# A change to a kernel

A Trainium2 kernel in raw Bass. Each change is traced through the code before it is run; then its result is given, and at the end why.

## The inputs

From the reference program:

~~~python
kernel_name = 'mk_gnn_preln_d4_gnn_r16_e0aee0'
~~~

The reference program's inputs, by name, type and shape:

~~~text
x: float32 [6250, 16]
src: int32 [206250]
dst: int32 [206250]
edge_attr_16: float32 [206250, 16]
edge_attr_6: float32 [206250, 6]
L0_gnn_W_gcn: float32 [16, 48]
L0_gnn_W1: float32 [48, 32]
L0_gnn_b1: float32 [32]
L0_gnn_W2: float32 [32, 16]
L0_gnn_b2: float32 [16]
L1_gnn_W1: float32 [6, 64]
L1_gnn_b1: float32 [64]
L1_gnn_W2: float32 [64, 256]
L1_gnn_b2: float32 [256]
L1_gnn_bias: float32 [16]
L1_gnn_gamma: float32 [16]
L1_gnn_beta: float32 [16]
L2_gnn_W1: float32 [64, 32]
L2_gnn_b1: float32 [64]
L2_gnn_W2: float32 [16, 64]
L2_gnn_b2: float32 [16]
L3_gnn_W_msg: float32 [16, 256]
L3_gnn_b_msg: float32 [256]
L3_gnn_W_attn: float32 [16, 256]
L3_gnn_b_attn: float32 [256]
~~~

## The kernel

This version passes the check below. Parts that the changes do not touch are left out, as marked.

~~~python
from contextlib import ExitStack
import concourse.bass as bass
from concourse import mybir
from concourse.alu_op_type import AluOpType as ALU
F32 = mybir.dt.float32
BF16 = mybir.dt.bfloat16
F16 = mybir.dt.float16
I32 = mybir.dt.int32
ACT = mybir.ActivationFunctionType
AX = mybir.AxisListType
P = 128
N = 6250
C = -(-N // P)
NP = C * P
E = 206250
L = -(-E // P)
D = 16
J = 26
NB = L // J
QB = 4
LQ = 440
NQ = P * LQ
NBQ = LQ // QB
EQ = P * L // 4
RW = 32
# ... lines 26 to 28 left out
T2 = 18
# ... lines 30 to 35 left out
NBLK = 8
GW = 4
NPIECE = 3
GP = 3
JP = J - GP * GW
# ... lines 41 to 45 left out
    def do(self, ins):
        ins.then_inc(self.sem, 1)
        self.n += 1
        return self.n
    def wait(self, n):
        self.eng.wait_ge(self.sem, self.base + n)
    def sync(self):
        self.eng.wait_ge(self.sem, self.base + self.n)
    def to(self, ins):
        self.do(ins)
        self.sync()
# ... lines 57 to 64 left out
def gnn_kernel(nc, a, out):
    ctx = ExitStack()
    def sb(name, shape, dt=F32, c=ctx):
        return c.enter_context(nc.sbuf_tensor(name, shape, dt))
# ... lines 69 to 74 left out
    tab = [dram(f"tab{k}", ((NP, NP, NP, 2 * NP)[k], (D, 2 * D, T2, 2 * D)[k])) for k in range(4)]
# ... lines 76 to 85 left out
    with ctx:
        ident = sb("ident", [P, P])
# ... lines 88 to 95 left out
        same = sb("same", [P, L])
# ... lines 97 to 100 left out
        edges_of = sb("edges_of", [P, LQ], I32)
        void = sb("void", [P, LQ, 4])
        void_src = sb("void_src", [P, LQ, 4], I32)
# ... lines 104 to 107 left out
        src_lo = sb("src_lo", [P, L])
        src_hi = sb("src_hi", [P, L])
# ... lines 110 to 119 left out
        through = sb("through", [P, P])
# ... lines 121 to 123 left out
        srci = sb("srci", [P, L], I32)
# ... lines 125 to 165 left out
        class At:
            def __init__(self, k, i=None):
                self.k, self.i, self.b = k, i, k % 2
            def of(self, per, more):
                return self.k * per + more if self.i is None else self.i * (2 * per) + (self.k * per + more)
            def half(self, per, more):
                return self.k // 2 * per + more if self.i is None else self.i * per + (self.k // 2 * per + more)
            def cols(self, size=J, more=0):
                return bass.ds(self.of(size, more), size)
            def plus(self, d):
                return At(self.k + d, self.i)
        def walk(e, n, step, ch=None, per=0, head=0, tail=2):
            for k in range(head):
                step(At(k))
            with e.Fori(0, (n - head - tail) // 2) as i:
                if ch:
                    ch.loop(i, 2 * per)
                step(At(head, i))
                step(At(head + 1, i))
            if ch:
                ch.end((n - head - tail) // 2)
            for k in range(n - tail, n):
                step(At(k))
# ... lines 189 to 191 left out
        c, sbl, psl, seml = stage("prep")
# ... lines 193 to 474 left out
        def turn_wait(e, s, value):
            e.wait_ge(s, value)
            e.sem_inc(s_turns, 1)
        def indices(idx, b):
            return bass.IndirectOffsetOnAxis(ap=idx[:, b:b + 1], axis=0)
# ... lines 480 to 529 left out
        c, sbl, psl, seml = stage("gcn")
# ... lines 531 to 605 left out
                    def ahead(at, g):
                        mask(at, g)
                        nxt, g = (at, g + 2) if g + 2 < GP else (at.plus(1), g + 2 - GP)
                        if nxt.k < NB:
                            chosen(nxt, g)
# ... lines 611 to 714 left out
        c, sbl, psl, seml = stage("gcn_nodes")
        with c:
            G = 7
# ... lines 718 to 789 left out
        c, sbl, psl, seml = stage("nnconv")
# ... lines 791 to 795 left out
        JN = J - GN * GW
        NG = -(-J // 4)
        with c:
# ... lines 799 to 823 left out
            with nc.Block() as block:
# ... lines 825 to 865 left out
                def _(e):
                    def gather(at):
# ... lines 868 to 871 left out
                        for j in range(JN):
                            e.indirect_dma_start(out=got[at.b][:, j, :], out_offset=None, in_=tab[1],
                                                 in_offset=indices(idx[at.b], j)).then_inc(s_got[at.b], 16)
                    walk(e, NB, gather, head=2)
                @block.tensor
                def _(e):
# ... lines 878 to 888 left out
                    def matrices(at, g):
                        rounds = -(-min(2 * g + 2, JJ) * P // WT)
                        turn_wait(e, s_relu, at.of(2 * QT, 2 * rounds + 2))
                        turn_wait(e, s_msg, at.of(NG, g + 1))
                        to = pw[(at.b * NG + g) % 2]
                        for j in range(2 * g, min(2 * g + 2, JJ)):
                            mm = [e.matmul(to[:, t * 512 + (j - 2 * g) * 256:t * 512 + (j - 2 * g + 1) * 256],
                                           tT[at.b][t * H1:(t + 1) * H1, j * P:(j + 1) * P], W2[t * H1:(t + 1) * H1, :],
                                           start=True, stop=True) for t in range(2)]
                        for t in range(2):
                            mm[t].then_inc(s_edge[t], 1)
                    def summed(at, g):
# ... lines 901 to 903 left out
                        for n in range(NC):
                            for part in range(NPIECE):
                                mm = e.matmul(pacc[:, :],
# ... lines 907 to 910 left out
                    def picked(at, g):
# ... lines 912 to 914 left out
                        for j in range(GW):
                            at_col = q * GW * 2 * D + j * 2 * D
                            mm = e.matmul(psel[:, at_col:at_col + 2 * D], held[q][:, j * P:(j + 1) * P], pick2[:, :],
                                          start=True, stop=True)
                        mm.then_inc(s_sel, 1)
                    def step(at):
                        nxt = at.plus(1)
# ... lines 922 to 942 left out
                def _(e):
# ... lines 944 to 958 left out
                    def step(at):
# ... lines 960 to 974 left out
                def _(e):
# ... lines 976 to 999 left out
                    def ahead(at, g):
                        mask(at, g)
                        if at.k < NB - 1:
                            chosen(at.plus(1), g)
# ... lines 1004 to 1020 left out
                    def step(at):
# ... lines 1022 to 1044 left out
        c, sbl, psl, seml = stage("bn")
# ... lines 1046 to 1091 left out
        c, sbl, psl, seml = stage("quads")
        with c:
# ... lines 1094 to 1116 left out
            with nc.Block() as block:
# ... lines 1118 to 1131 left out
                def _(e):
                    e.iota(edge_i[:, :], pattern=[[4, LQ]], base=0, channel_multiplier=4 * LQ).then_inc(s_pool, 1)
                    e.iota(lane_i[:, :], pattern=[[0, 1]], base=0, channel_multiplier=LQ).then_inc(s_pool, 1)
                    e.wait_ge(s_zd, 32)
                    e.wait_ge(s_row, 1)
                    for q in range(C):
                        e.indirect_dma_start(out=quad_rows, out_offset=indices(first_quad, q), in_=row[:, q, :],
                                             in_offset=None, bounds_check=NQ - 1, oob_is_err=False).then_inc(s_put, 16)
                @block.tensor
                def _(e):
# ... lines 1142 to 1146 left out
                    e.transpose(pe[0:3, 0:P], ends[:, :], ident[:, :]).then_inc(s_thr, 1)
                    e.wait_ge(s_sh, 1)
                    e.transpose(pc[:, 0:3], shifted[:, :], ident[0:3, 0:3]).then_inc(s_back, 1)
# ... lines 1150 to 1244 left out
        c, sbl, psl, seml = stage("sheaf")
        H2 = 64
        JH = J // 2
        NR = 4
        PAIR = 64
        HH = NHI // 2
        QS = LQ // NB
        QR = LQ - NB * QS
        with c:
            line_at = [sbl(f"line_at{b}", [P, QS], I32) for b in range(2)]
            line = [sbl(f"line{b}", [P, QS, 4, RW]) for b in range(2)]
            rest_at = sbl("rest_at", [P, QR], I32)
            rest = sbl("rest", [P, QR, 4, RW])
# ... lines 1258 to 1262 left out
            idx = [sbl(f"idx{b}", [P, J], I32) for b in range(2)]
# ... lines 1264 to 1268 left out
            got = [sbl(f"got{b}", [P, J, PAIR]) for b in range(2)]
# ... lines 1270 to 1283 left out
            run = [sbl(f"run{b}", [P, J, D]) for b in range(2)]
            from_src = sbl("from_src", [P, C, D])
            banks = ExitStack()
            lows = [sb(f"sheaf_lows{q}", [P, JH, P], BF16, banks) for q in range(2)]
            hot_lo = sb("sheaf_hot_lo", [P, JH, P], BF16, banks)
            wide = [[sb(f"sheaf_wide{b}{q}", [P, NPIECE, JH, P], BF16, banks) for q in range(2)] for b in range(2)]
            hot_hi = [sb(f"sheaf_hot_hi{q}", [P, NHI], BF16, banks) for q in range(NR)]
            pg, pv, pacc = ([ps(f"sheaf_{n}{q}", [P, 512], banks) for q in range(2)] for n in ("g", "v", "acc"))
# ... lines 1292 to 1301 stand in the diff
            s_got = (s_got_l, s_got_r)
            start_rows = starts.rearrange("(p l) f -> p l f", p=P)
# ... lines 1304 to 1306 left out
            JA = 2 * parts[0][1]
            with nc.Block() as block:
                @block.sync
                def _(e):
# ... lines 1311 to 1320 left out
                    e.dma_start(b2.rearrange("k (n f) -> k n f", f=D),
                                a["L2_gnn_b2"][:, None, :].to_broadcast([1, 2 * JH, D])).then_inc(s_w, 16)
# ... lines 1323 to 1333 stand in the diff
                            turn_wait(e, s_begT, at.of(1, 4))
                            load_begun(at.plus(5))
# ... lines 1336 to 1341 left out
                    for part in range(NPIECE):
                        e.dma_start(b2_rows[part:part + 1, :], b2_parts[:, part, :]).then_inc(s_w, 16)
# ... lines 1344 to 1353 stand in the diff
                @block.gpsimd
# ... lines 1355 to 1397 stand in the diff
                    e.sem_inc(s_acc, NR)
                    def turned(at, g):
                        q = (at.b * NG + g) % 2
                        turn_wait(e, s_gTc, at.of(NG, g + 1))
                        e.transpose(pg[q][:, 0:P], got[at.b][:, 2 * g:2 * g + 2, :].rearrange("p t f -> p (t f)"),
                                    ident[:, :]).then_inc(s_gT, 1)
# ... lines 1404 to 1411 left out
                    def vectors(at, g):
                        q = (at.b * NG + g) % 2
                        turn_wait(e, s_zc, at.of(NG, g + 3))
                        for j in range(2):
# ... lines 1416 to 1420 left out
                            mm = e.matmul(pv[half][:, col * 2 * D:(col + 1) * 2 * D],
                                          zT[q][:, j * P:(j + 1) * P], W2[:, :],
                                          start=False, stop=False, skip_group_check=True)
                        mm.then_inc(s_used, 1)
                    def phase(at, part, sums=()):
                        groups = range(*parts[part])
                        steps, sums = len(groups) + 2, list(sums)
                        if part == 0:
                            turn_wait(e, s_held, at.of(1, 1))
                        n = 16 * (JA, J - JA)[part]
                        turn_wait(e, s_got[part][at.b], at.half(n, n))
# ... lines 1432 to 1437 left out
                    def add(at, j):
                        half, col = divmod(j, JH)
                        if col == 0:
                            turn_wait(e, s_wide, at.of(2, half + 1))
                        turn_wait(e, s_hot, at.of(J, j + 1))
                        for part in range(NPIECE):
                            for k in range(2):
                                mm = e.matmul(pacc[k][:, 0:HH], wide[at.b][half][:, part, col, :],
                                              hot_hi[(at.b * J + j) % NR][:, k * HH:(k + 1) * HH],
                                              start=False, stop=False, skip_group_check=True)
                        mm.then_inc(s_acc, 1)
                    def step(at):
# ... lines 1450 to 1464 left out
                def _(e):
# ... lines 1466 to 1468 left out
                    def low_digits(at, half):
                        if at.k > 0:
                            e.wait_ge(s_lo, at.of(2, half - 1))
                        e.copy(lows[half][:, :, :],
                               src_lo[:, bass.ds(at.of(J, half * JH), JH)][:, :, None].to_broadcast([P, JH, P])).then_inc(s_lows, 1)
# ... lines 1474 to 1498 left out
                    def begins(at):
                        e.wait_ge(s_begun[at.b], at.half(16, 16))
                        if at.k > 0:
                            e.wait_ge(s_scan, at.of(1, 0))
                            e.copy(begunT[at.b][:, :, 0], heldT[1 - at.b][:, :, J]).then_inc(s_begT_part, 1)
                        e.copy(same_h[:, :, 1:], same[:, None, at.cols()].to_broadcast([P, T2, J])).then_inc(s_begT_part, 1)
                        e.copy(begunT[at.b][:, :, 1:], begun[at.b].rearrange("p j f -> p f j")).then_inc(s_begT, 1)
                    def held(at):
                        e.wait_ge(s_scan, at.of(1, 1))
                        e.copy(got[at.b][:, :, T2:2 * T2], heldT[at.b][:, :, 1:].rearrange("p f j -> p j f")).then_inc(s_held, 1)
                    def runs_of(at):
                        if at.k > 0:
                            e.wait_ge(s_run, at.of(1, 0))
                        e.copy(same_r[:, :, 1:], same[:, None, at.cols()].to_broadcast([P, D, J])).then_inc(s_same, 1)
                    def put_out(at):
                        e.wait_ge(s_run, at.of(1, 1))
                        e.wait_ge(s_kept[at.b], at.half(1, 1))
                        e.copy(run[at.b][:, :, :], runT[at.b][:, :, 1:].rearrange("p f j -> p j f")).then_inc(s_out, 1)
                    def step(at):
# ... lines 1518 to 1537 left out
                def _(e):
# ... lines 1539 to 1551 left out
                    for c0 in range(0, L, NHI):
                        cols = slice(c0, min(c0 + NHI, L))
                        digit = number_i[:, 0:cols.stop - c0]
                        ch.to(e.tensor_scalar(digit, srci[:, cols], NLO - 1, None, ALU.bitwise_and))
# ... lines 1556 to 1563 stand in the diff
                        if part < NPIECE - 1:
                            ch.to(e.tensor_tensor(b2[:, :], b2[:, :], b2_parts[:, part, :], ALU.subtract))
                    e.sem_inc(s_parts, 1)
                    two = [P, JH, 2, D]
                    def rows(t):
                        return t.rearrange("p f j -> p (f j)")
                    def hold(at):
                        e.wait_ge(s_begT, at.of(1, 1))
                        e.wait_ge(s_begT_part, at.of(2, 1))
                        if at.k >= 2:
                            e.wait_ge(s_held, at.of(1, -1))
                        ch.do(e.tensor_tensor_scan(rows(heldT[at.b]), rows(same_h), rows(begunT[at.b]), 0.0, ALU.mult, ALU.add))
                        ch.tell(s_scan)
                    def sums(at):
                        e.wait_ge(s_same, at.of(1, 1))
                        if at.k >= 2:
                            e.wait_ge(s_out, at.of(1, -1))
# ... lines 1581 to 1637 left out
                    def half_step(at, half, chosen=True):
                        nxt = at.plus(1)
                        cols = list(range(half * JH, (half + 1) * JH)) if chosen else []
                        if at.k < NB - 1:
                            n = 16 * (JA, J - JA)[half]
                            e.wait_ge(s_got[half][nxt.b], nxt.half(n, n))
                            if cols:
                                choose(at, cols.pop(0))
# ... lines 1646 to 1651 stand in the diff
                                for make in level:
                                    n = ch.do(make())
                                if cols and k % 4 != 3:
                                    choose(at, cols.pop(0))
                                ch.wait(n)
                                if k == n_msg - 1:
                                    e.sem_inc(s_vfree, 1)
                                    if half == 1:
                                        e.sem_inc(s_msg, 1)
                                if k == n_msg:
                                    e.sem_inc(s_lo, 1)
                            e.sem_inc(s_wide, 1)
# ... lines 1664 to 1669 stand in the diff
                        if at.k < NB - 3:
                            hold(at.plus(3))
                    for b in range(2):
                        hold(At(b))
# ... lines 1674 to 1680 stand in the diff
            n7 = NHI // 7
            turn = prod.rearrange("p j t f -> p (j t f)")[:, 0:NHI]
            back = line[0].rearrange("p q n f -> p (q n f)")[0:n7, :].rearrange("p (t n) -> p t n", t=7)
            with nc.Block() as block:
# ... lines 1685 to 1695 left out
                def _(e):
                    e.wait_ge(s_u, 2)
                    for t in range(7):
                        mm = e.transpose(pg[t // 4][0:n7, t % 4 * P:(t % 4 + 1) * P], turn[:, t * n7:(t + 1) * n7], ident[:, :])
                    mm.then_inc(s_t, 1)
# ... lines 1701 to 1709 left out
            s_n, = seml("n")
# ... lines 1711 to 1721 left out
        c, sbl, psl, seml = stage("attn")
        CH = D * D
        E4 = 4 * QB
# ... lines 1725 to 1747 stand in the diff
                @block.sync
                def _(e):
                    e.wait_ge(s_one, 1)
                    for r0 in range(0, P, RW):
                        for t, n in ((Wc[r0:r0 + D, 0:CH], a["L3_gnn_W_attn"]), (Wc[r0:r0 + D, CH:], a["L3_gnn_W_msg"]),
                                     (Wc[r0 + D:r0 + D + 1, 0:CH], a["L3_gnn_b_attn"]),
# ... lines 1754 to 1756 left out
                    def load(at):
                        e.dma_start(line[at.b].rearrange("p q n f -> p q (n f)"), line_rows[:, at.cols(QB), :]).then_inc(s_line[at.b], 16)
                    def load_next(at):
                        turn_wait(e, s_got[at.b], at.half(16 * E4, 16 * E4))
                        turn_wait(e, s_turn, at.of(1, 1))
                        load(at.plus(2))
                    for k in range(2):
# ... lines 1764 to 1776 stand in the diff
                    def sources(at):
                        turn_wait(e, s_line[at.b], at.half(16, 16))
                        if at.k >= 2:
                            turn_wait(e, s_t, at.of(2 * QB, 2 - 2 * QB))
                        ids = line[at.b].bitcast(I32)
                        for q in range(QB):
                            for n in range(4):
                                e.indirect_dma_start(out=got[at.b][:, 4 * q + n, :], out_offset=None, in_=tab[3],
                                                     in_offset=indices(ids[:, q, n, :], D + 2)).then_inc(s_got[at.b], 16)
                    walk(e, NBQ, sources, head=2)
# ... lines 1787 to 1793 stand in the diff
                        for q in range(QB):
                            mm = e.transpose(pturn[:, q * P:(q + 1) * P], line[at.b][:, q, :, :].rearrange("p n f -> p (n f)"),
                                             ident[:, :])
                        mm.then_inc(s_turn, 1)
                    def matrices(at, q, half):
                        if q + half == 0:
                            turn_wait(e, s_ef, at.of(1, 2))
                        turn_wait(e, s_t, at.of(2 * QB, 2 * q + half + 1))
                        for n in range(2):
                            r0 = (2 * half + n) * RW
                            e.matmul(pw[half][:, n * 512:(n + 1) * 512], efT[at.b][r0:r0 + RW, q, :], Wc[r0:r0 + RW, :],
                                     start=True, stop=True).then_inc(s_col[n], 1)
                    def quad_sum(at, q):
# ... lines 1807 to 1823 stand in the diff
                            matrices(At(0), q, half)
                    turned(At(1))
                    walk(e, NBQ, step, head=2)
                    for q in range(QB):
                        quad_sum(At(NBQ - 1), q)
                @block.scalar
                def _(e):
                    e.sem_inc(s_ef, 1)
                    e.sem_inc(s_x, 3)
                    def features(at):
                        e.wait_ge(s_turn, at.of(1, 1))
                        e.copy(efT[at.b].rearrange("p q n -> p (q n)"), pturn[:, :]).then_inc(s_ef, 1)
# ... lines 1836 to 1843 stand in the diff
                            features(at.plus(2))
                    features(At(0))
                    features(At(1))
                    walk(e, NBQ, step)
                @block.vector
                def _(e):
                    ch = Chain(e, s_v)
                    ch.do(e.memset(Wc[:, :], 0.0))
                    ch.do(e.memset(off[:, 0:CH], -BIG))
                    ch.do(e.memset(off[:, CH:], 0.0))
                    ch.do(e.memset(S[1][:, QB - 1, 0:CH], -BIG))
                    ch.do(e.memset(S[1][:, QB - 1, CH:], 0.0))
# ... lines 1856 to 1858 left out
                    def times(at, q, half):
# ... lines 1860 to 1867 stand in the diff
                                        pw[half].rearrange("p (i o) -> p i o", o=D),
                                        got[at.b][:, 2 * n:2 * n + 2, :].rearrange("p n f -> p (n f)")[:, :, None].to_broadcast(
                                            [P, 4 * D, D]),
# ... lines 1871 to 1877 stand in the diff
                            scalar=same_q[:, bass.ds(at.of(QB, q), 1)], in1=pq[q % 2][:, :],
                            op0=ALU.mult, op1=ALU.add).then_inc(s_taken, 1)
                    def a_block(at):
                        Sb, Tb, So = S[at.b], T[at.b], S[1 - at.b]
                        prev, nxt = at.plus(-1), at.plus(1)
                        more, before = at.k < NBQ - 1, at.k > 0
                        def forward(q):
                            return ch.do(e.scalar_tensor_tensor(
                                out=Sb[:, q, 0:CH], in0=So[:, QB - 1, 0:CH] if q == 0 else Sb[:, q - 1, 0:CH],
                                scalar=apart_q[:, bass.ds(at.of(QB, q), 1)], in1=Sb[:, q, 0:CH], op0=ALU.add, op1=ALU.max))
# ... lines 1888 to 1891 left out
                        def ahead(*which):
                            for q, half in which:
                                if more:
                                    times(nxt, q, half)
                        def add(q):
# ... lines 1897 to 1924 stand in the diff
                            ch.do(e.tensor_tensor(to, to, Sb[:, half, None, 0:CH].to_broadcast([P, QB // 2, 4, CH]), ALU.subtract))
                            ch.tell(s_sub)
                        ch.to(e.tensor_tensor(drop[:, :], So[:, QB - 1, 0:CH], Sb[:, 0, 0:CH], ALU.subtract))
# ... lines 1928 to 1940 stand in the diff
                                              So[:, QB - 1, CH:].rearrange("p (t c) -> p t c", t=2),
                                              scale[:, None, :].to_broadcast([P, 2, CH]), ALU.mult))
                        ch.sync()
                    for q in range(QB):
                        for half in range(2):
                            times(At(0), q, half)
                    walk(e, NBQ, a_block, ch, 2 + QB + QB - 1 + 2 + 2 + 1, head=2)
                    for q in range(QB):
                        sums(At(NBQ - 1), q)
                    e.wait_ge(s_taken, NBQ * QB + 2)
                    e.sem_inc(s_state, 1)
            banks.close()
# ... lines 1953 to 1963 left out
            G = 7
# ... lines 1965 to 1968 left out
            s_u, s_pt, s_d, s_ex, s_sh, s_pb, s_own, s_mrg, s_put, s_at0, s_at1, s_done, s_more = seml(
                "u", "pt", "d", "ex", "sh", "pb", "own", "mrg", "put", "at0", "at1", "done", "more")
            s_at = (s_at0, s_at1)
            def of_inputs(t):
                return t.rearrange("p g (i o) -> p g o i", i=D)
            with nc.Block() as block:
                @block.tensor
                def _(e):
                    for k in range(6):
                        e.transpose((pT, pB)[k // 4][:, k % 4 * P:(k % 4 + 1) * P],
                                    last_state[:, k * P:(k + 1) * P], ident[:, :]).then_inc(s_pt, 1)
                    e.wait_ge(s_sh, 1)
                    for k in range(6):
                        e.transpose((pC, pD)[k // 4][:, k % 4 * P:(k % 4 + 1) * P], sh[:, k, :], ident[:, :]).then_inc(s_pb, 1)
                @block.gpsimd
                def _(e):
                    e.indirect_dma_start(out=own[:, :], out_offset=None, in_=states,
                                         in_offset=indices(own_quad, 0)).then_inc(s_own, 16)
                    for k in range(C // G):
                        if k >= 2:
                            e.wait_ge(s_done, k - 1)
                        for g in range(G):
                            e.indirect_dma_start(out=st[k % 2][:, g, :], out_offset=None, in_=states,
                                                 in_offset=indices(last_quad, k * G + g)).then_inc(s_at[k % 2], 16)
                        if k == 1:
                            e.wait_ge(s_mrg, 1)
                            e.indirect_dma_start(out=merged, out_offset=indices(carry_q, 0), in_=row[:, :],
                                                 in_offset=None, bounds_check=NP - 1, oob_is_err=False).then_inc(s_put, 16)
# ... lines 1997 to 2002 left out
                def _(e):
                    e.wait_ge(s_d, 1)
                    e.activation(ea[:, :, :], ea[:, :, :], ACT.Exp).then_inc(s_ex, 1)
                    e.activation(eb[:, :, :], eb[:, :, :], ACT.Exp).then_inc(s_ex, 1)
                    e.wait_ge(s_d, 2)
                    e.activation(e1[:, :], e1[:, :], ACT.Exp).then_inc(s_ex, 1)
                    e.activation(e2[:, :], e2[:, :], ACT.Exp).then_inc(s_ex, 1)
                @block.vector
                def _(e):
# ... lines 2012 to 2058 left out
                    for k in range(C // G):
                        e.wait_ge(s_at[k % 2], 16 * G * (k // 2 + 1))
# ... lines 2061 to 2072 left out
        c, sbl, psl, seml = stage("store")
        s_out, = seml("out")
        with nc.Block() as block:
            @block.sync
            def _(e):
                e.dma_start(out, x[:, :, :]).then_inc(s_out, 16)
                e.wait_ge(s_out, 16)
# ... lines 2080 to 2083 left out
def kernel(**inputs):
# ... lines 2085 to 2087 left out
    got = {k: np.asarray(v) for k, v in inputs.items()}
# ... lines 2089 to 2121 left out
~~~

## The check

Each version is built for the chip and then run in the instruction-level simulator with its race detector on. The run must end, and the outputs must be finite and agree with the reference within bounds. A version can fail by a data race, a semaphore race, a deadlock, NaN or inf, wrong values, a read of memory that it has not written, or a refusal by the build. The simulator fills memory that was never written with NaN and refuses most reads of bytes that still belong to an earlier tile. The race detector takes semaphore waits and drains, with what follows from them, as order. Queue order serves between TensorE's matmuls and transposes, except in the row-tile case below; on another engine it does not order a compute instruction's write after an earlier compute instruction's read, whatever the distance. It also counts as data races, when nothing orders them, two engines on one PSUM bank and 32-partition quadrant, reads included; two matmuls from different row tiles of one tiling mode into one bank and quadrant; and two Pool instructions in which different Q7 cores both read or both write the same 16 partitions, the cores being counted from each operand's start partition. A wait on an engine's compute instruction covers its earlier compute instructions. Most reads of SBUF or PSUM bytes last written under another tensor's name are refused, padding included.

## Change 1, to the kernel above

~~~diff
--- before.py
+++ after.py
@@ -1292,10 +1292,10 @@
             pz = ps("sheaf_z", [P, 1024], banks)
             s_v, s_w, s_one, s_pool, s_parts, s_gT, s_gTc, s_zc, s_used, s_vc, s_vfree, s_hot, s_acc, s_wide, s_lows = seml(
                 "v", "w", "one", "pool", "parts", "gT", "gTc", "zc", "used", "vc", "vfree", "hot", "acc", "wide", "lows")
-            s_lo, s_msg, s_idx, s_held, s_scan, s_begT, s_begT_part, s_run, s_same, s_out = seml(
-                "lo", "msg", "idx", "held", "scan", "begT", "begT_part", "run", "same", "out")
+            s_lo, s_msg, s_held, s_scan, s_begT, s_begT_part, s_run, s_same, s_out = seml(
+                "lo", "msg", "held", "scan", "begT", "begT_part", "run", "same", "out")
             s_z = seml("z_even", "z_odd")
-            s_at, s_rest, s_mk = seml("line_at", "rest", "mk")
+            s_at, s_rest, s_mk, s_ids = seml("line_at", "rest", "mk", "ids")
             s_ln, s_lst = (seml(f"{n}0", f"{n}1") for n in ("ln", "lst"))
             line_rows = quad_lines.rearrange("(p l) f -> p l f", p=P)
             s_begun, s_got_l, s_got_r, s_st, s_kept = (seml(f"{n}0", f"{n}1") for n in ("begun", "got_l", "got_r", "st", "kept"))
@@ -1323,11 +1323,11 @@
                     def load_begun(at):
                         e.dma_start(begun[at.b][:, :, :], start_rows[:, at.cols(), :]).then_inc(s_begun[at.b], 16)
                     def put_lines(at):
-                        turn_wait(e, s_mk, at.of(2, 4))
+                        turn_wait(e, s_mk, at.of(1, 2))
+                        turn_wait(e, s_ids, at.of(1, 2))
                         e.dma_start(line_rows[:, at.cols(QS), :], line[at.b].rearrange("p q n f -> p q (n f)")).then_inc(s_lst[at.b], 16)
                     def step(at):
-                        if at.k > 0:
-                            put_lines(at.plus(-1))
+                        put_lines(at)
                         e.wait_ge(s_out, at.of(1, 1))
                         e.dma_start(run_rows[:, at.cols(), :], run[at.b][:, :, :]).then_inc(s_st[at.b], 16)
                         if at.k < NB - 5:
@@ -1344,10 +1344,10 @@
                     for b in range(3):
                         e.wait_ge(s_begT, b + 1)
                         load_begun(At(b + 2))
-                    e.wait_ge(s_mk, 2)
+                    e.wait_ge(s_mk, 1)
+                    e.wait_ge(s_ids, 1)
                     e.dma_start(line_rows[:, NB * QS:, :], rest.rearrange("p q n f -> p q (n f)")).then_inc(s_w, 16)
                     walk(e, NB, step, head=2, tail=6)
-                    put_lines(At(NB - 1))
                     for b in range(2):
                         e.wait_ge(s_lst[b], 16 * (NB // 2))
                     e.wait_ge(s_w, 16 * (15 + NPIECE + 1))
@@ -1355,43 +1355,37 @@
                 def _(e):
                     e.iota(number_i[:, :], pattern=[[1, NHI]], base=0, channel_multiplier=0).then_inc(s_pool, 1)
                     e.wait_ge(s_one, 1)
-                    def fix(t, cols):
-                        e.tensor_copy(t[:, :, :, D + 1], void[:, cols, :]).then_inc(s_mk, 1)
-                        ids = t.bitcast(I32)[:, :, :, D + 2]
-                        e.tensor_tensor(ids, ids, void_src[:, cols, :], ALU.add).then_inc(s_mk, 1)
+                    def sources(at):
+                        if at.k >= 2:
+                            turn_wait(e, s_msg, at.of(1, -1))
+                        for j in range(J):
+                            e.indirect_dma_start(out=got[at.b][:, j, 0:T2], out_offset=None, in_=tab[2],
+                                                 in_offset=indices(idx[at.b], j)).then_inc(s_got[int(j >= JA)][at.b], 16)
                     def lines(at):
                         if at.k >= 2:
+                            turn_wait(e, s_at, at.of(1, -1))
                             turn_wait(e, s_lst[at.b], at.half(16, 0))
-                        e.tensor_copy(line_at[at.b][:, :], edges_of[:, at.cols(QS)]).then_inc(s_at, 1)
-                        turn_wait(e, s_at, at.of(1, 2))
                         for q in range(QS):
                             e.indirect_dma_start(out=line[at.b][:, q, :, :].rearrange("p n f -> p (n f)"), out_offset=None,
                                                  in_=a["lines"], in_offset=indices(line_at[at.b], q)).then_inc(s_ln[at.b], 16)
-                    def fixed(at):
+                    def sent_to(t, cols):
+                        ids = t.bitcast(I32)[:, :, :, D + 2]
+                        e.tensor_tensor(ids, ids, void_src[:, cols, :], ALU.add).then_inc(s_ids, 1)
+                    def ids_of(at):
                         turn_wait(e, s_ln[at.b], at.half(16 * QS, 16 * QS))
-                        fix(line[at.b], at.cols(QS))
+                        sent_to(line[at.b], at.cols(QS))
                     def step(at):
                         sources(at)
+                        if at.k > 0:
+                            ids_of(at.plus(-1))
                         lines(at)
-                        if at.k > 0:
-                            fixed(at.plus(-1))
-                    def sources(at):
-                        if at.k >= 2:
-                            turn_wait(e, s_msg, at.of(1, -1))
-                        e.tensor_copy(idx[at.b][:, :], srci[:, at.cols()]).then_inc(s_idx, 1)
-                        turn_wait(e, s_idx, at.of(1, 1))
-                        for j in range(J):
-                            e.indirect_dma_start(out=got[at.b][:, j, 0:T2], out_offset=None, in_=tab[2],
-                                                 in_offset=indices(idx[at.b], j)).then_inc(s_got[int(j >= JA)][at.b], 16)
-                    e.tensor_copy(rest_at[:, :], edges_of[:, NB * QS:]).then_inc(s_at, 1)
-                    e.wait_ge(s_at, 1)
                     for q in range(QR):
                         e.indirect_dma_start(out=rest[:, q, :, :].rearrange("p n f -> p (n f)"), out_offset=None,
                                              in_=a["lines"], in_offset=indices(rest_at, q)).then_inc(s_rest, 16)
                     e.wait_ge(s_rest, 16 * QR)
-                    fix(rest, slice(NB * QS, LQ))
+                    sent_to(rest, slice(NB * QS, LQ))
                     walk(e, NB, step, head=2)
-                    fixed(At(NB - 1))
+                    ids_of(At(NB - 1))
                 @block.tensor
                 def _(e):
                     e.wait_ge(s_w, 16 * (15 + NPIECE))
@@ -1556,8 +1550,21 @@
                         ch.to(e.tensor_copy(src_lo[:, cols], digit))
                         ch.to(e.tensor_scalar(digit, srci[:, cols], NLO.bit_length() - 1, None, ALU.arith_shift_right))
                         ch.to(e.tensor_copy(src_hi[:, cols], digit))
+                    for b in range(2):
+                        ch.do(e.tensor_copy(idx[b][:, :], srci[:, b * J:(b + 1) * J]))
+                        ch.do(e.tensor_copy(line_at[b][:, :], edges_of[:, b * QS:(b + 1) * QS]))
+                    ch.to(e.tensor_copy(rest_at[:, :], edges_of[:, NB * QS:]))
                     e.sem_inc(s_one, 1)
                     e.sem_inc(s_vfree, 2)
+                    def fix(t, cols):
+                        e.tensor_copy(t[:, :, :, D + 1], void[:, cols, :]).then_inc(s_mk, 1)
+                    def fixed(at):
+                        e.wait_ge(s_ln[at.b], at.half(16 * QS, 16 * QS))
+                        fix(line[at.b], at.cols(QS))
+                        if at.k < NB - 2:
+                            e.tensor_copy(line_at[at.b][:, :], edges_of[:, at.plus(2).cols(QS)]).then_inc(s_at, 1)
+                    e.wait_ge(s_rest, 16 * QR)
+                    fix(rest, slice(NB * QS, LQ))
                     e.wait_ge(s_w, 16 * 15)
                     for part in range(NPIECE):
                         ch.to(e.tensor_copy(b2_parts[:, part, :], b2[:, :]))
@@ -1646,6 +1653,8 @@
                             e.wait_ge(s_vc, nxt.of(2, half + 3))
                             levels = messages(nxt, half)
                             n_msg = len(levels)
+                            if half == 1 and nxt.k < NB - 2:
+                                levels[0].append(lambda: e.tensor_copy(idx[nxt.b][:, :], srci[:, nxt.plus(2).cols()]))
                             for k, level in enumerate(levels + widened(nxt, half)):
                                 if k == n_msg + 4 and nxt.k >= 2:
                                     e.wait_ge(s_acc, at.of(J, (half + 1) * JH - J + NR))
@@ -1664,6 +1673,7 @@
                         for j in cols:
                             choose(at, j)
                     def step(at):
+                        fixed(at)
                         half_step(at, 0)
                         sums(at)
                         half_step(at, 1)
@@ -1674,7 +1684,7 @@
                     for half in range(2):
                         half_step(At(-1), half, chosen=False)
                     hold(At(2))
-                    walk(e, NB, step, ch, 2 * 28 + 3, head=2, tail=4)
+                    walk(e, NB, step, ch, 2 * 28 + 4, head=2, tail=4)
                     e.wait_ge(s_acc, NB * J + NR)
                     e.wait_ge(s_out, NB)
             s_u, s_t, s_sent, s_from = seml("u", "t", "sent", "from")
@@ -1725,23 +1735,22 @@
         with c:
             banks = ExitStack()
             S = [sbl(f"S{b}", [P, QB, S3]) for b in range(2)]
-            Wc = sb("attn_Wc", [P, 2 * CH], c=banks)
-            off = sb("attn_off", [1, 2 * CH], c=banks)
+            carried, scale, drop = (src_lo[:, c0:c1] for c0, c1 in ((0, 2 * CH), (2 * CH, 3 * CH), (3 * CH, 4 * CH)))
+            off = src_lo[0:1, 4 * CH:6 * CH]
+            Wc = src_hi[:, 0:2 * CH]
+            efT = [src_hi[:, (b + 1) * QB * P:(b + 2) * QB * P].rearrange("p (q n) -> p q n", n=P) for b in range(2)]
             line = [sb(f"attn_line{b}", [P, QB, 4, RW], c=banks) for b in range(2)]
             got = [sb(f"attn_got{b}", [P, E4, 2 * D], c=banks) for b in range(2)]
-            efT = [sb(f"attn_efT{b}", [P, QB, P], c=banks) for b in range(2)]
             T = [sb(f"attn_T{b}", [P, QB, 4, 2 * CH], c=banks) for b in range(2)]
+            X = sb("attn_X", [P, QB, 4, 2 * CH], c=banks)
             two = sb("attn_two", [P, QB, 2, CH], c=banks)
-            drop = sb("attn_drop", [P, CH], c=banks)
-            scale = sb("attn_scale", [P, CH], c=banks)
-            carried = sb("attn_carried", [P, 2 * CH], c=banks)
             pw = [ps(f"attn_w{q}", [P, 1024], banks) for q in range(2)]
             pq = [ps(f"attn_q{q}", [P, 512], banks) for q in range(2)]
             pturn = ps("attn_turn", [P, 512], banks)
             s_w, s_v, s_one, s_turn, s_ef, s_t, s_prod, s_quad, s_taken, s_sub, s_e, s_x, s_state = seml(
                 "w", "v", "one", "turn", "ef", "t", "prod", "quad", "taken", "sub", "e", "x", "state")
             s_col = seml("col_even", "col_odd")
-            s_line, s_got, s_sc = (seml(f"{n}0", f"{n}1") for n in ("line", "got", "sc"))
+            s_line, s_got, s_tops, s_sc = (seml(f"{n}0", f"{n}1") for n in ("line", "got", "tops", "sc"))
             state_rows = states.rearrange("(p l) f -> p l f", p=P)
             halves = (slice(0, QB // 2), slice(QB // 2, QB))
             with nc.Block() as block:
@@ -1764,13 +1773,20 @@
                         load(At(k))
                     for k in range(2):
                         load_next(At(k))
+                    def keep_tops(at):
+                        turn_wait(e, s_sub, at.of(2, 1))
+                        e.dma_start(state_rows[:, at.cols(QB), 0:CH], S[at.b][:, :, 0:CH]).then_inc(s_tops[at.b], 16)
                     def keep(at):
                         if at.k < NBQ - 4:
                             load_next(at.plus(2))
+                        if at.k < NBQ - 1:
+                            keep_tops(at.plus(1))
                         turn_wait(e, s_state, at.of(1, 1))
-                        e.dma_start(state_rows[:, at.cols(QB), :], S[at.b][:, :, :]).then_inc(s_sc[at.b], 16)
+                        e.dma_start(state_rows[:, at.cols(QB), CH:], S[at.b][:, :, CH:]).then_inc(s_sc[at.b], 16)
+                    keep_tops(At(0))
                     walk(e, NBQ, keep, tail=4)
                     for b in range(2):
+                        e.wait_ge(s_tops[b], 16 * (NBQ // 2))
                         e.wait_ge(s_sc[b], 16 * (NBQ // 2))
                 @block.gpsimd
                 def _(e):
@@ -1787,7 +1803,6 @@
                 @block.tensor
                 def _(e):
                     e.wait_ge(s_w, 16 * 5 * (P // RW))
-                    e.sem_inc(s_quad, 2 * QB)
                     def turned(at):
                         turn_wait(e, s_line[at.b], at.half(16, 16))
                         turn_wait(e, s_ef, at.of(1, 1))
@@ -1807,17 +1822,24 @@
                         turn_wait(e, s_prod, at.of(2, q // 2 + 1))
                         turn_wait(e, s_taken, at.of(QB, q + 1))
                         for n in range(4):
-                            mm = e.matmul(pq[q % 2][:, :], ident[:, :], T[at.b][:, q, n, :], start=n == 0, stop=n == 3)
+                            mm = e.matmul(pq[q % 2][:, :], ident[:, :], X[:, q, n, :], start=n == 0, stop=n == 3)
                         mm.then_inc(s_quad, 1)
+                    def quad_matrices(at, q):
+                        if at.k < NBQ:
+                            for half in range(2):
+                                matrices(at, q, half)
+                    def quad_sums(at, half):
+                        if at.k >= 0:
+                            for q in range(QB // 2):
+                                quad_sum(at, QB // 2 * half + q)
                     def step(at):
-                        for q in range(QB):
-                            if at.k > 0:
-                                quad_sum(at.plus(-1), q)
-                            if at.k < NBQ - 1:
-                                for half in range(2):
-                                    matrices(at.plus(1), q, half)
+                        quad_matrices(at.plus(1), 0)
+                        quad_sums(at.plus(-1), 0)
+                        for q in range(1, QB):
+                            quad_matrices(at.plus(1), q)
                         if at.k < NBQ - 2:
                             turned(at.plus(2))
+                        quad_sums(at.plus(-1), 1)
                     turned(At(0))
                     for q in range(QB):
                         for half in range(2):
@@ -1836,8 +1858,9 @@
                     def step(at):
                         for n, half in enumerate(halves):
                             e.wait_ge(s_sub, at.of(2, n + 1))
-                            to = T[at.b][:, half, :, 0:CH]
-                            e.activation(to, to, ACT.Exp).then_inc(s_x, 1)
+                            if at.k > 0:
+                                e.wait_ge(s_quad, at.of(QB, QB // 2 * (n + 1) - QB))
+                            e.activation(X[:, half, :, 0:CH], T[at.b][:, half, :, 0:CH], ACT.Exp).then_inc(s_x, 1)
                         e.wait_ge(s_e, at.of(1, 1))
                         e.activation(scale[:, :], drop[:, :], ACT.Exp).then_inc(s_x, 1)
                         if at.k < NBQ - 2:
@@ -1860,8 +1883,8 @@
                         n = 2 * q + half
                         if n == 0:
                             e.wait_ge(s_got[at.b], at.half(16 * E4, 16 * E4))
-                        if half == 0:
-                            e.wait_ge(s_quad, at.of(QB, q + 1))
+                            if at.k >= 2:
+                                e.wait_ge(s_prod, at.of(2, -2))
                         for t in range(2):
                             e.wait_ge(s_col[t], at.of(2 * QB, n + 1))
                         e.tensor_tensor(T[at.b][:, q, 2 * half:2 * half + 2, :].rearrange("p n (i o) -> p (n i) o", o=D),
@@ -1871,7 +1894,9 @@
                                         ALU.mult).then_inc(s_t, 1)
                     def sums(at, q):
                         Sb = S[at.b]
-                        e.wait_ge(s_quad, at.of(QB, q + 1 + 2 * QB))
+                        if q == 0 and at.k >= 2:
+                            e.wait_ge(s_sc[at.b], at.half(16, 0))
+                        e.wait_ge(s_quad, at.of(QB, q + 1))
                         e.wait_ge(s_taken, at.of(QB, q + 2))
                         e.scalar_tensor_tensor(
                             out=Sb[:, q, CH:], in0=carried[:, :] if q == 0 else Sb[:, q - 1, CH:],
@@ -1897,28 +1922,22 @@
                             if before:
                                 sums(prev, q)
                         e.wait_ge(s_t, at.of(2 * QB, 2 * QB + 2))
+                        ch.to(e.tensor_tensor(two[:, :, :, :], Tb[:, :, 0:2, 0:CH], Tb[:, :, 2:4, 0:CH], ALU.max))
                         if at.k >= 2:
-                            e.wait_ge(s_sc[at.b], at.half(16, 0))
-                        ch.to(e.tensor_tensor(two[:, :, :, :], Tb[:, :, 0:2, 0:CH], Tb[:, :, 2:4, 0:CH], ALU.max))
+                            e.wait_ge(s_tops[at.b], at.half(16, 0))
                         ch.to(e.tensor_tensor(Sb[:, :, 0:CH], two[:, :, 0, :], two[:, :, 1, :], ALU.max))
-                        for q in range(2):
+                        for q, cols in enumerate((((0, 0), (0, 1)), ((1, 0), (1, 1)), ((2, 0),), ((2, 1),))):
                             n = forward(q)
-                            ahead((q, 0), (q, 1))
-                            add(q)
+                            ahead(*cols)
                             ch.wait(n)
-                        n = forward(2)
-                        ahead((2, 0))
-                        ch.wait(n)
-                        n = forward(3)
-                        ahead((2, 1))
-                        ch.wait(n)
                         n = back(2)
-                        add(2)
+                        add(0)
                         ch.wait(n)
                         n = back(1)
                         ahead((3, 0))
                         ch.wait(n)
                         back(0)
+                        add(1)
                         ch.sync()
                         for half in halves:
                             to = Tb[:, half, :, 0:CH]
@@ -1928,13 +1947,14 @@
                         ch.do(e.tensor_scalar(drop[:, :], drop[:, :], 0.0, None, ALU.min))
                         ch.tell(s_e)
                         ahead((3, 1))
+                        add(2)
                         add(3)
                         if before:
                             e.wait_ge(s_taken, at.of(QB, 2))
                             e.sem_inc(s_state, 1)
                         for n, half in enumerate(halves):
                             e.wait_ge(s_x, at.of(3, 3 + n + 1))
-                            e.tensor_tensor(Tb[:, half, :, CH:], Tb[:, half, :, CH:], Tb[:, half, :, 0:CH],
+                            e.tensor_tensor(X[:, half, :, CH:], Tb[:, half, :, CH:], X[:, half, :, 0:CH],
                                             ALU.mult).then_inc(s_prod, 1)
                         e.wait_ge(s_x, at.of(3, 6))
                         ch.do(e.tensor_tensor(carried[:, :].rearrange("p (t c) -> p t c", t=2),
~~~

### Trace

1. The diff in order:
   - Sheaf semaphores: `s_idx` goes, `s_ids` comes.
   - Sync: `put_lines(at)` runs in its own step and waits on `s_mk` and `s_ids`.
   - Pool: the index copies leave. `lines` waits on `s_at`, and `ids_of` adds `void_src`.
   - Vector start: copies into `idx`, `line_at` and `rest_at`, plus `fix` and `fixed`.
   - Vector `half_step`: an idx copy is appended to `levels[0]`, and the chain count goes from 59 to 60.
   - Attn memory: `carried`, `scale`, `drop`, `off`, `Wc` and `efT` become slices of `src_lo` and `src_hi`. A single `X` is new, and so is `s_tops`.
   - Attn sync: the store of S splits into tops and the rest.
   - Attn tensor: sums read `X`, the step is reordered, and the `s_quad` preload is gone.
   - Attn scalar: Exp writes `X`, with a wait on `s_quad` if `at.k > 0`.
   - Attn vector: `times` waits on `s_prod`, `sums` waits on `s_sc` if `at.k >= 2`, the adds move, and products go to `X`.

2. Sheaf sizes: L=1612, NB=62, QS=7, QR=6. Is `idx[b]` overwritten under a gather? In half 1 the copy follows the waits on both `s_got[0][nxt.b]` and `s_got[1][nxt.b]`, each at its full count. The reader `sources(k)` waits for `s_msg` k-1, which is raised after block k-2's level 0 was waited. At(-1) writes ids for block 2, and at=58 (nxt 59 < 60) writes those for 61. One more `ch.do` per step gives 60. Closed.

3. Line indices: `fixed(k)` waits for all 7 gathers of block k, then writes `line_at` for k+2 and brings `s_at` to k+1. `lines(k)` waits for k-1, which is `fixed(k-2)`. The last write, at k=59, serves 61. The first two buffers and `rest_at` are written and synced before `s_one`. These counts hold.

4. Line stores: `rest` gives `s_mk`=1 and `s_ids`=1, and block k brings each to k+2, which `at.of(1, 2)` asks for. Pool writes column D+2 and Vector column D+1, so the bytes are disjoint. Can Sync block? `put_lines(k)` needs `ids_of(k)` in Pool step k+1, after `sources(k+1)`, which needs messages of block k-1 from Vector step k-2. `lines(k)` needs the store of k-2. Every edge points to earlier work, so no cycle appears.

5. Attn slices: CH=256. `src_lo` is cut at 512, 768, 1024 and 1536; `src_hi` at 512, 1024 and 1536; all lie below 1612. The name and dtype are one, and the stages are separate Blocks. Space grows by X = 32768 B less 12288 B moved out, so 20480 B. The global total cannot be formed from the printed lines.

6. PE against Vector: step k does matrices (k+1, 0), sums (k-1, 0..1), matrices (k+1, 1..3), `turned(k+2)`, then sums (k-1, 2..3). Vector block k runs `times` up to (3,0) for k+1, with `add(0)` and `add(1)` before the subtraction and `add(2)` and `add(3)` after it. Sums (k-1, 2..3) need `s_taken` from sums (k-1, 0..1), which come earlier. The preload of 8 on `s_quad` is gone and `sums` drops its `2 * QB`, so the values match. No hang here.

7. X has one slot. Is ACT's overwrite ordered after PE's reads? The wait is `if at.k > 0: e.wait_ge(s_quad, at.of(QB, QB // 2 * (n + 1) - QB))`. Scalar calls `walk(e, NBQ, step)` with head=0 and tail=2, where NBQ=110. The loop body is traced for At(0, i) and At(1, i). At(0, i) has Python `k` 0 on every trip, so blocks 0, 2, 4, ..., 106 carry no `s_quad` wait. Odd blocks do, and so do tail blocks 108 and 109.

8. Does another edge cover block 2? Exp on half 0 waits for `s_sub` 5. Vector reaches that after `add(0)` and `add(1)`, which waited for `s_quad` 5 and 6, so PE's reads of X[:, 0:2] by block 1 are finished. Exp on half 1 waits for `s_sub` 6, which still follows only those. PE's reads of X[:, 2:4] for block 1 raise `s_quad` to 7 and 8, and Vector waits for these in `add(2)` and `add(3)`, after `ch.tell(s_sub)`.

9. Other candidates for that edge: `s_col` for (3, 0) of block 3 precedes PE's second pair of sums. `features` in Scalar step 1 waits for `turned(3)`, which PE issues in step 1, before step 2's sums. `s_e` from step 1 is older still. Nothing orders ACT's write of X[:, 2:4, :, 0:256] in block 2 after PE's reads for block 1. By the Trainium skill's big-picture page, engines are parallel and synchronise only through semaphores. This is a data race, and it recurs at each even loop block.

10. Is the same guard form wrong elsewhere? `sums(at, q)` has `if q == 0 and at.k >= 2` waiting for `s_sc[at.b]`. Vector's walk has head=2, and `prev = at.plus(-1)` of At(2, i) is At(1, i), so `at.k` is 1. Odd blocks 3, 5, ... omit the wait. Their writes to `S[1][:, q, CH:]` meet the DMA reading block j-2's `S[1][:, :, CH:]`. In block j+1 Vector waited for `s_tops[0]` only, the store of j-1's tops. The Trainium skill's DMA page says completion is not FIFO per issuing engine, and `s_tops[0]` is not this store's semaphore. A second unordered pair.

11. `times` with nxt: in the loop nxt.k is 3 or 4, so its `s_prod` wait is present: block k+1 waits for 2k, the products of k-1, before refilling T. Tops: `s_tops` is waited under `at.k >= 2` with k 2 or 3, present. X's CH half is written after `add(3)`, which waited for the sums; closed.

12. Forecast: no hang, unwritten read or refusal was established in the printed lines. Two missing waits, both from Python `k` staying small inside the dynamic loop, leave ACT against PE on X and Vector against a DMA on S[1]. The X pair is present from block 2 on every schedule, so the race detector should report it first.

Verdict before the run: it fails with a data race (chance of passing: 4 in 100).

### Result

The version failed with a data race.

~~~text
RaceCondition: Single-core race (core 0)
WRITE(attn_X) without proper synchronization with prior op READ(attn_X) which is PE instruction #27180, but this WRITE is only synchronized with PE instructions through #27173.
Prior Instruction I-13501 :  PE Matmult out=[dt.float32@attn_q0_set:[[512, 128], [1, 512]]] in=[dt.float32@attn_X_set+4096:[[8192, 128], [1, 512]], dt.float32@ident_set:[[128, 128], [1, 128]]] start_tensor_calc=True stop_tensor_calc=False tile_size=(128, 128) tile_position=(0, 0) 
Current Instruction I-13773 : ACT Activation wait:S[attn_sub]>=R[Activation_tmp_13770] out=[dt.float32@attn_X_set+4096:[[8192, 128], [512, 8], [1, 256]]] in=[dt.float32@attn_T0_set+4096:[[8192, 128], [512, 8], [1, 256]], 0, 1, 0] func=ActivationFunctionType.Exp  update:S[attn_x]++1
~~~

## Trying a fix

Steps 7 to 9 found it: `attn_X_set+4096` is X[:, 2:4], the PE read opens q=2's sum in `attn_q0`, and the ACT write is Exp's second half in an even block. ACT's walk must start its loop above `k` 0. Step 10's `sums` guard is the same slip and needs mending too.

~~~diff
--- before.py
+++ after.py
@@ -1868,5 +1868,5 @@
                     features(At(0))
                     features(At(1))
-                    walk(e, NBQ, step)
+                    walk(e, NBQ, step, head=2)
                 @block.vector
                 def _(e):
@@ -1895,5 +1895,5 @@
                     def sums(at, q):
                         Sb = S[at.b]
-                        if q == 0 and at.k >= 2:
+                        if q == 0 and at.k > 0:
                             e.wait_ge(s_sc[at.b], at.half(16, 0))
                         e.wait_ge(s_quad, at.of(QB, q + 1))
~~~

With head=2 every block but 0 waits for `s_quad` 4k-2 and 4k. PE reaches those sums without needing Exp of block k, so no cycle appears. The `sums` guard now covers odd loop blocks; at block 1 its count is 0 and passes at once, and block 3 waits for 16, the store of block 1. The space total is unchanged. A fault hidden in left-out lines is the remaining risk. Chance of passing: 87 in 100.

The patched version passed the check.

The run confirms that ACT against PE on X is gone and that no race, deadlock or wrong value remains in the simulator; the patched version was not run on a chip. The patch cures the fault. It adds only waits: the missing ones, and two kinds that order nothing new, Exp's wait for half 0 in even blocks, which step 8 found already covered, and the zero count in `sums` at block 1. What it gives up is Exp running ahead of PE's reads in even blocks, which was the fault. The `sums` hunk was not tested alone, so its need rests on the code.

## Why change 1 failed

A Python guard is evaluated once per traced body, so a wait under `if at.k > 0:` is absent from every trip of a body traced with `k` 0. That rule comes from the code. Before the change Exp wrote in place into the two-slot `T`, and `times` waited for `s_quad` before it refilled a slot. S had one store, awaited in `a_block` itself, where the loop's `k` is 2 or 3. The Trainium skill's big-picture page calls unsynchronised access a real hazard, so on a chip late matmuls could sum overwritten values; that was not run.

The trace in hindsight. Steps 7 and 8 decided it, and the message bears out the half, the even block and the engines. Recounted and holding: 110 blocks, loop blocks 0 to 107 on Scalar, `s_sub` 5 and 6, X 32768 bytes against 12288 moved. Step 10's second fault follows from the code, for odd blocks 3 to 105; no run shows it, and the patched version builds that wait. Step 10 does not say which store is issued first: the tops store of j-1 is not the later one. `keep` for block j-2 calls `keep_tops(at.plus(1))` before it issues the store of `S[at.b][:, :, CH:]`, so the awaited `s_tops[0]` belongs to a DMA issued before the one in question and cannot show that it has finished. Step 5 left the space total open; the patched version has the same allocations and builds, which settles it.

To carry over. When a wait stands under a Python test of the block index in a body also traced for a dynamic loop, evaluate the test with the index of the loop's traced calls, shifted calls such as `at.plus(-1)` included, and compare it with the peeled head. Do this anew when a buffer drops to one slot or a wait moves into a function called with a shifted index.
